# A change to a kernel

A Trainium2 kernel in raw Bass. Each change is traced through the code before it is run; then its result is given, and at the end why.

## The inputs

The reference program's inputs, by name, type and shape:

~~~text
x: float32 [4, 256, 128]
ctx_1024: float32 [4, 256, 128]
mask_BxSxS2_ik0: int32 [4, 256, 256]
L0_xattn_w_q: float32 [128, 128]
L0_xattn_w_k: float32 [128, 128]
L0_xattn_w_v: float32 [128, 128]
L0_xattn_w_o: float32 [128, 128]
L0_xattn_b_o: float32 [128]
L0_ffn_gate_w: float32 [32, 128]
L0_ffn_gate_bias: float32 [32]
L0_ffn_expert_gate: float32 [32, 64, 128]
L0_ffn_expert_up: float32 [32, 64, 128]
L0_ffn_expert_down: float32 [32, 128, 64]
L0_ffn_shared_gate: float32 [128, 128]
L0_ffn_shared_up: float32 [128, 128]
L0_ffn_shared_down: float32 [128, 128]
~~~

## The kernel

This version passes the check below. Parts that the changes do not touch are left out, as marked.

~~~python
from contextlib import ExitStack
import numpy as np
import concourse.bass as bass
from concourse import mybir
F32 = mybir.dt.float32
F32R = mybir.dt.float32r
BF16 = mybir.dt.bfloat16
I32 = mybir.dt.int32
ALU = mybir.AluOpType
ACT = mybir.ActivationFunctionType
AX = mybir.AxisListType
P = 128
B, S, D = 4, 256, 128
H, DK = 16, 8
T = B * S
NC = T // P
QC = S // P
PAIRS = H // 2
PARTS = 3
BLOCKS = 6
STACK = BLOCKS * DK
STACKM = STACK + PARTS
HALFP = P // 2
VW = 32
VSLOT = VW // 2
E, I = 32, 64
NG, GE = 4, 8
TOPK = 8
FF = E * I + 2 * I
NI = FF // P
HALF = T // 2
HC = HALF // P
MASKED = -float(2**30)
QSCALE = float(1.0 / np.sqrt(np.float32(DK)))
EPS = 1e-5
ROUTED_SCALING = 2.5
FILL = -3.0e38
TAKEN = 3.0e38
PART_RING = 4
LAG = 2
AHEAD = 12
SPANS = [(0, S), (S, S), (2 * S, 2 * S)]
def build(nc, x, ctxT, wqT, wkT, wvT, woT, bo, maskq, maskT, gwT, gbias, wgT, wuT, wdT,
          ident, identb, sel, ones, qk_dram, m_dram, outT):
    with ExitStack() as ctx:
        def sb(name, shape, dt):
            return ctx.enter_context(nc.sbuf_tensor(name, shape, dt))
        def sb_twice(first, then):
            with ExitStack() as early:
                before = [early.enter_context(nc.sbuf_tensor(*t)) for t in first]
            return before, [sb(*t) for t in then]
        def psum(name, shape, dt=F32):
            return ctx.enter_context(nc.psum_tensor(name, shape, dt))
        def sem(name):
            return ctx.enter_context(nc.semaphore(name))
# ... lines 56 to 74 left out
        xnT = sb("xnT", [P, T], F32)
        stack = sb("stack", [P, PAIRS, 2, T], BF16)
        vs = sb("vs", [P, NC, H, VW], F32)
        def vs_of(u):
            return vs[:, :, :, :].rearrange("p c (g u j) w -> p (c g) u j w", u=2, j=4)[:, :, u]
        top = sb("top", [P, B, QC, H], F32)
        top_rest = sb("top_rest", [P, QC, H], F32)
        ntop = sb("ntop", [P, QC, PARTS, H], BF16)
# ... lines 83 to 86 left out
             ("hidh", [P, PART_RING, HALF], F32R), ("hidl", [P, PART_RING, HALF], F32R)])
        (ctxT_sb, qp, kp, rest_q, rest_k, wq_sb, wk_sb, wv_sb), (wdh, wdl, eneg, wparts) = sb_twice(
            [("ctxT_sb", [P, T], F32), ("qp", [P, PARTS, T], BF16), ("kp", [P, PARTS, T], BF16),
             ("rest_q", [P, HALF], F32), ("rest_k", [P, HALF], F32),
             ("wq_sb", [P, P], F32), ("wk_sb", [P, P], F32), ("wv_sb", [P, P], F32)],
            [("wdh", [P, NI, D], F32R), ("wdl", [P, NI, D], F32R), ("eneg", [P, T], F32),
             ("wparts", [P, NC, PARTS, E], BF16)])
# ... lines 94 to 109 left out
        w_sb = sb("w_sb", [P, FF], F32)
        wgh = sb("wgh", [P, FF], F32R)
        wgl = sb("wgl", [P, FF], F32R)
        wuh = sb("wuh", [P, FF], F32R)
        wul = sb("wul", [P, FF], F32R)
        m_flat = m_sb[:, :, :, :, :].rearrange("p a b c k -> p (a b c k)")
        wd_sb = m_flat[:, 0:FF].bitcast(F32).rearrange("p (c d) -> p c d", d=D)
# ... lines 117 to 136 left out
        t_ps = psum("t_ps", [P, 2, 512])
# ... lines 138 to 143 left out
        d_mq = [sem(f"loaded_maskq{b}") for b in range(B)]
        d_mt = [sem(f"loaded_maskT{b}") for b in range(B)]
        d_gw, d_gb, d_wg, d_wu, d_wd, d_sel, d_ones = (sem(f"loaded_{n}") for n in ("gw", "gb", "wg", "wu", "wd", "sel", "ones"))
        q_out = [sem(f"q_parts_in_dram{i}") for i in range(len(SPANS))]
        k_out = [sem(f"k_parts_in_dram{i}") for i in range(len(SPANS))]
        stack_in = [sem(f"stacks_loaded{i}") for i in range(len(SPANS))]
        m_out = [sem(f"maxima_in_dram{b}") for b in range(B)]
        m_in = [sem(f"maxima_loaded{b}") for b in range(B)]
        pool_set = sem("pool_set")
# ... lines 153 to 160 left out
        k_ps, q_ps = sem("k_ps"), sem("q_ps")
        k_high, q_high = sem("k_high"), sem("q_high")
        k_rest, q_rest = sem("k_rest"), sem("q_rest")
        k_low, q_low = sem("k_low"), sem("q_low")
        v_ps = sem("v_ps")
# ... lines 166 to 184 left out
        w_rounded = sem("w_rounded")
# ... lines 186 to 194 left out
        wd_split = sem("wd_split")
        down_done = sem("down_done")
        yT_ready = sem("yT_ready")
        stored = sem("stored")
        uses = [("xnT", 0), ("xnT", 1), ("ntop", 0), ("xnT", 2)]
        for b in range(B):
            if b == B - 1:
                uses += [("eneg", 0)]
# ... lines 203 to 211 left out
        def use(*key):
            return uses.index(tuple(key))
        pair_col = [(b, p) for b in range(B) for p in range(PAIRS)]
        NP = len(pair_col)
        def span_of(b):
            return min(b, 2)
        block = ctx.enter_context(nc.Block())
        @block.sync
        def _(sp):
# ... lines 221 to 224 left out
            sp.dma_start(ctxT_sb[:, 0:S], ctxT[:, 0:S]).then_inc(d_ctx, 16)
            sp.dma_start(id_sb[:, :], ident).then_inc(d_id, 16)
            sp.dma_start(wq_sb[:, :], wqT).then_inc(d_wq, 16)
            sp.dma_start(x_sb[:, QC:NC, :], xv[:, QC:NC, :]).then_inc(d_xrest, 16)
            def to_dram(which, parts, i, part, count, block, times, out):
                t0, n = SPANS[i]
                src = parts[:, part:part + count, t0:t0 + n]
                if times > 1:
                    src = src.broadcast_to([P, times, n])
                sp.dma_start(qk_dram[block:block + count * times, :, which, t0:t0 + n].rearrange("c r t -> r c t"),
                             src).then_inc(out, 16)
            def k_to_dram(i):
                sp.wait_ge(k_low, i + 1)
                for block, count in ((0, 3), (3, 2), (5, 1)):
                    to_dram(1, kp, i, 0, count, block, 1, k_out[i])
            def q_to_dram(i):
                sp.wait_ge(q_high, 2 * i + 1)
                to_dram(0, qp, i, 0, 1, 0, 3, q_out[i])
                sp.wait_ge(q_high, 2 * i + 2)
                to_dram(0, qp, i, 1, 1, 3, 2, q_out[i])
                sp.wait_ge(q_low, i + 1)
                to_dram(0, qp, i, 2, 1, 5, 1, q_out[i])
            def stacks_back(i):
                t0, n = SPANS[i]
                sp.wait_ge(k_out[i], 48)
                sp.wait_ge(q_out[i], 48)
                src = qk_dram.rearrange("c (d j p) w t -> j (c d) (p w) t", d=DK, j=2)
                for j in range(2):
                    sp.dma_start(stack[HALFP * j:HALFP * j + STACK, :, :, t0:t0 + n].rearrange("r p w t -> r (p w) t"),
                                 src[j, :, :, t0:t0 + n]).then_inc(stack_in[i], 16)
            sp.dma_start(wv_sb[:, :], wvT).then_inc(d_wv, 16)
            sp.dma_start(idb_sb[:, :], identb).then_inc(d_idb, 16)
            k_to_dram(0)
            sp.dma_start(ctxT_sb[:, S:T], ctxT[:, S:T]).then_inc(d_ctxrest, 16)
# ... lines 259 to 261 left out
            k_to_dram(1)
            q_to_dram(1)
            stacks_back(1)
            for b in range(B):
                sp.wait_ge(ntopT_ready, b + 1)
                sp.dma_start(m_dram[b], ntopT[:, b % 2, :]).then_inc(m_out[b], 16)
                sp.wait_ge(m_out[b], 16)
                src = m_dram[b].rearrange("(c p j) t -> j c p t", c=PARTS, j=2)
                for j in range(2):
                    sp.dma_start(stack[HALFP * j + STACK:HALFP * j + STACKM, :, 0, b * S:(b + 1) * S],
                                 src[j]).then_inc(m_in[b], 16)
                if b == 0:
                    k_to_dram(2)
                    q_to_dram(2)
                    stacks_back(2)
            for f in range(2):
                sp.wait_ge(yT_ready, f + 1)
                sp.dma_start(outT[:, f * HALF:(f + 1) * HALF], yT[:, f * HALF:(f + 1) * HALF]).then_inc(stored, 16)
            sp.wait_ge(stored, 32)
        @block.gpsimd
        def _(pool):
# ... lines 283 to 310 left out
            for c in range(NC):
                last = nc.gpsimd.tensor_tensor(xb_sb[:, c, :], x_sb[:, c, :], bo_sb[:, :], ALU.add)
            last.then_inc(bo_added, 1)
            pool.wait_ge(stack_in[len(SPANS) - 1], 32)
            pool.dma_start(w_sb[:, :], wgT).then_inc(d_wg, 16)
            pool.wait_ge(biasq_ready, B)
            pool.wait_ge(biast_ready, B)
            pool.dma_start(wd_sb[:, :, :], wdT.rearrange("(c p) d -> p c d", p=P)).then_inc(d_wd, 16)
# ... lines 319 to 323 left out
            def rstd2_step(b):
                pool.wait_ge(var2_ready, b + 1)
                cs = slice(QC * b, QC * b + QC)
                nc.gpsimd.tensor_tensor(rstd2[:, cs], vareps2[:, cs], minus_half[:, cs], ALU.pow).then_inc(rstd2_ready, 1)
            for r, (hi, lo) in enumerate(((wgh, wgl), (wuh, wul))):
                pool.wait_ge(w_rounded, r + 1)
                nc.gpsimd.tensor_tensor(lo[:, :], w_sb[:, :], hi[:, :].bitcast(F32), ALU.subtract).then_inc(w_split, 1)
                if r == 0:
                    pool.wait_ge(w_split, 1)
                    pool.dma_start(w_sb[:, :], wuT).then_inc(d_wu, 16)
                    rstd2_step(0)
            rstd2_step(1)
            pool.wait_ge(wd_split, 1)
            nc.gpsimd.tensor_tensor(wdl[:, :, :], wd_sb[:, :, :], wdh[:, :, :].bitcast(F32),
                                    ALU.subtract).then_inc(wd_split, 1)
            rstd2_step(2)
            for k in range(2 * NI):
# ... lines 341 to 346 left out
        def _(pe):
            def m_use(*key):
                n = use(*key)
                if n:
                    pe.wait_ge(m_read, n)
            def k_proj(i):
                t0, n = SPANS[i]
                if i:
                    pe.wait_ge(d_ctxrest, 16)
                    pe.wait_ge(k_rest, i)
                nc.tensor.matmul(t_ps[:, 0, 0:n], wk_sb[:, :], ctxT_sb[:, t0:t0 + n],
                                 start=True, stop=True).then_inc(k_ps, 1)
            def x_transposes(i):
                t0, n = SPANS[i]
                m_use("xnT", i)
                pe.wait_ge(xn_ready, (t0 + n) // P)
                for c in range(n // P):
                    last = nc.tensor.transpose(m_ps[:, c * P:(c + 1) * P], xn[:, t0 // P + c, :], id_sb[:, :])
                last.then_inc(m_written, 1)
            def q_proj(i):
                t0, n = SPANS[i]
                pe.wait_ge(xnT_ready, i + 1)
                if i:
                    pe.wait_ge(q_rest, i)
                nc.tensor.matmul(t_ps[:, 1, 0:n], wq_sb[:, :], xnT[:, t0:t0 + n],
                                 start=True, stop=True).then_inc(q_ps, 1)
            def v_proj(i):
                pe.wait_ge(v_ready if i else d_wv, 2 * i if i else 16)
                for c in range(4):
                    last = nc.tensor.matmul(o_ps[:, c * P:(c + 1) * P],
                                            ctxT_sb[:, (4 * i + c) * P:(4 * i + c + 1) * P], wv_sb[:, :],
                                            start=True, stop=True)
                last.then_inc(v_ps, 1)
            def scores(n):
                b, p = pair_col[n]
                t0 = b * S
                r = 2 * (n % 2)
                if n >= 2:
                    pe.wait_ge(top_ready, n - 1)
                if p == 0:
                    pe.wait_ge(biasq_ready, b + 1)
                    pe.wait_ge(stack_in[span_of(b)], 32)
                for j in range(2):
                    nc.tensor.matmul(s_ps[:, r + j, :], idb_sb[:, :], biasq[:, b, :, :],
                                     start=True, stop=False, skip_group_check=True)
                for c in range(QC):
                    for j in range(2):
                        rows = slice(HALFP * j, HALFP * j + STACK)
                        last = nc.tensor.matmul(s_ps[:, r + j, c * S:(c + 1) * S],
                                                stack[rows, p, 0, t0 + c * P:t0 + (c + 1) * P],
                                                stack[rows, p, 1, t0:t0 + S],
                                                start=False, stop=True, skip_group_check=True)
                last.then_inc(s_ready, 1)
            def scores_t(n):
                b, p = pair_col[n]
                t0 = b * S
                if n == 0:
                    pe.wait_ge(k_rest, len(SPANS))
                    pe.wait_ge(q_rest, len(SPANS))
                    pe.wait_ge(d_ones, 32)
                if p == 0:
                    pe.wait_ge(biast_ready, b + 1)
                    pe.wait_ge(m_in[b], 32)
                for j in range(2):
                    if n >= 1:
                        pe.wait_ge(p_ready, 2 * n - 1 + j)
                    nc.tensor.matmul(t_ps[:, j, :], idb_sb[:, :], biast[:, b, :, :],
                                     start=True, stop=False, skip_group_check=True)
                    rows = slice(HALFP * j, HALFP * j + STACKM)
                    for c in range(QC):
                        last = nc.tensor.matmul(t_ps[:, j, c * S:(c + 1) * S],
                                                stack[rows, p, 1, t0 + c * P:t0 + (c + 1) * P],
                                                stack[rows, p, 0, t0:t0 + S],
                                                start=False, stop=True, skip_group_check=True)
                    last.then_inc(t_ready, 1)
            def pv(q):
                b, g, u = q // 4, q // 2 % 2, q % 2
                pe.wait_ge(p_ready, 4 * q + 4)
                if q == 0:
                    pe.wait_ge(v_ready, 4)
                    pe.wait_ge(pool_set, 2)
                if b >= 1 and u == 0:
                    pe.wait_ge(oT_ready, 2 * (b - 1) + g + 1)
                for c in range(QC):
                    for j in range(4):
                        n = 2 * q + j // 2
                        last = nc.tensor.matmul(o_ps[VW * j:VW * (j + 1), g * S:(g + 1) * S],
                                                vs[:, QC * b + c, 8 * g + 4 * u + j, :],
                                                prob[:, n % 4, j % 2, c, :],
                                                start=(u == 0 and c == 0), stop=(u == 1 and c == QC - 1),
                                                skip_group_check=True)
                last.then_inc(pv_done, 1)
            def ntop_transpose(b):
                m_use("ntop", b)
                pe.wait_ge(ntop_ready, b + 1)
                for c in range(QC):
                    last = nc.tensor.transpose(m_psb[0:PARTS * H, c * P:(c + 1) * P], ntop[:, c, :, :], idb_sb[:, :])
                last.then_inc(m_written, 1)
            def o_transpose(b, half):
                m_use("o", b, half)
                pe.wait_ge(oT_ready, 2 * b + half + 1)
                for c in range(QC):
                    last = nc.tensor.transpose(m_ps[:, c * P:(c + 1) * P], oT[:, half, c * P:(c + 1) * P], id_sb[:, :])
                last.then_inc(m_written, 1)
            def on_transpose(b):
                m_use("on", b)
                pe.wait_ge(o_ready, 2 * b + 2)
                for c in range(QC):
                    last = nc.tensor.transpose(m_ps[:, c * P:(c + 1) * P], o_sb[:, QC * b + c, :], id_sb[:, :])
                last.then_inc(m_written, 1)
# ... lines 457 to 465 left out
            def xn2_transpose(b):
                m_use("xn2T", b)
                pe.wait_ge(xn2_ready, b + 1)
                for c in range(QC):
                    last = nc.tensor.transpose(m_ps[:, c * P:(c + 1) * P], xn2[:, QC * b + c, :], id_sb[:, :])
                last.then_inc(m_written, 1)
# ... lines 472 to 495 left out
            def y_bank(f):
                return o_ps if f == 0 else m_ps
# ... lines 498 to 533 left out
            def down(k):
                f, i = divmod(k, NI)
                pe.wait_ge(hidh_ready, k + 1)
                if k == 0:
                    pe.wait_ge(wd_split, 2)
                out, h, l = y_bank(f)[:, :], hidh[:, k % PART_RING, :], hidl[:, k % PART_RING, :]
                nc.tensor.matmul(out, wdh[:, i, :], h, start=False, stop=False, skip_group_check=True)
                nc.tensor.matmul(out, wdl[:, i, :], h, start=False, stop=False, skip_group_check=True)
# ... lines 542 to 557 left out
            for n in range(AHEAD):
                scores(n)
                if n == PAIRS + 1:
                    ntop_transpose(0)
                    x_transposes(2)
                    q_proj(2)
            v_proj(1)
            for n in range(NP):
                b, p = pair_col[n]
                if n + AHEAD < NP:
                    scores(n + AHEAD)
                scores_t(n)
                if n >= 2 and n % 2 == 0:
                    pv(n // 2 - 1)
                if (b, p) == (B - 1, 0):
                    eneg_transpose(0)
# ... lines 574 to 599 left out
                    steps[k]()
        @block.scalar
        def _(act):
            def high_part(i, ps, bank, parts, high, scale):
                t0, n = SPANS[i]
                act.wait_ge(ps, i + 1)
                nc.scalar.activation(parts[:, 0, t0:t0 + n], t_ps[:, bank, 0:n], ACT.Copy, scale=scale).then_inc(high, 1)
            def mid_part(i, parts, high, rest_ready, rest):
                t0, n = SPANS[i]
                act.wait_ge(rest_ready, i + 1)
                nc.scalar.activation(parts[:, 1, t0:t0 + n], rest[:, 0:n], ACT.Copy).then_inc(high, 1)
            def v_copy(i):
                act.wait_ge(v_ps, i + 1)
                for u in range(2):
                    src = o_ps[:, :].rearrange("p (c u j d) -> p c u j d", u=2, j=4, d=DK)[:, :, u]
                    nc.scalar.activation(vs_of(u)[:, 8 * i:8 * i + 8, :, u * VSLOT:u * VSLOT + DK], src,
                                         ACT.Copy).then_inc(v_ready, 1)
            def xnT_copy(i):
                t0, n = SPANS[i]
                act.wait_ge(m_written, use("xnT", i) + 1)
                nc.scalar.activation(xnT[:, t0:t0 + n], m_ps[:, 0:n], ACT.Copy).then_inc(m_read, 1)
                act.wait_ge(m_read, use("xnT", i) + 1)
                act.sem_inc(xnT_ready, 1)
            def ntopT_copy(b):
                act.wait_ge(m_written, use("ntop", b) + 1)
                if b >= 2:
                    act.wait_ge(m_out[b - 2], 16)
                nc.scalar.activation(ntopT[:, b % 2, :], m_psb[0:PARTS * H, 0:S], ACT.Copy).then_inc(m_read, 1)
                act.wait_ge(m_read, use("ntop", b) + 1)
                act.sem_inc(ntopT_ready, 1)
            def exp(n):
                if n >= 4:
                    act.wait_ge(pv_done, (n - 4) // 2 + 1)
                for j in range(2):
                    act.wait_ge(t_ready, 2 * n + j + 1)
                    nc.scalar.activation(prob[:, n % 4, j, :, :].rearrange("p c q -> p (c q)"), t_ps[:, j, :],
                                         ACT.Exp).then_inc(p_ready, 1)
            def oT_copy(h):
                act.wait_ge(pv_done, 2 * h + 2)
                if h >= 2:
                    act.wait_ge(m_written, use("o", h // 2 - 1, h % 2) + 1)
                nc.scalar.activation(oT[:, h % 2, :], o_ps[:, h % 2 * S:(h % 2 + 1) * S], ACT.Copy).then_inc(oT_ready, 1)
            def onT_copy(b):
                act.wait_ge(m_written, use("on", b) + 1)
                nc.scalar.activation(onT[:, :], m_ps[:, 0:S], ACT.Copy).then_inc(m_read, 1)
                act.wait_ge(m_read, use("on", b) + 1)
                act.sem_inc(onT_ready, 1)
            def xh_copy(b):
                act.wait_ge(m_written, use("xn2T", b) + 1)
                nc.scalar.activation(xh[:, b * S:(b + 1) * S], m_ps[:, 0:S], ACT.Copy).then_inc(xh_ready, 1)
            def eneg_step(b):
                act.wait_ge(m_written, use("logit", b) + 1)
                nc.scalar.activation(eneg[0:E, b * S:(b + 1) * S], m_ps[0:E, 0:S], ACT.Exp, scale=-1.0).then_inc(m_read, 1)
                act.wait_ge(m_read, use("logit", b) + 1)
                act.sem_inc(eneg_ready, 1)
            def wT_copy(f):
                act.wait_ge(m_written, use("wT", f) + 1)
                nc.scalar.activation(wT[:, f * HALF:(f + 1) * HALF], m_psb[0:PARTS * E, 0:HALF], ACT.Copy).then_inc(m_read, 1)
                act.wait_ge(m_read, use("wT", f) + 1)
                act.sem_inc(wT_ready, 1)
            def w_high(r):
                act.wait_ge((d_wg, d_wu)[r], 16)
                nc.scalar.activation((wgh, wuh)[r][:, :], w_sb[:, :], ACT.Copy).then_inc(w_rounded, 1)
            def silu(k):
                act.wait_ge(g_ready, k + 1)
                if k >= 3:
                    act.wait_ge(gu_ready, k - 2)
                nc.scalar.activation(gate[:, k % 3, :], s_ps[:, k % 2, :], ACT.Silu).then_inc(gate_ready, 1)
            def hidden_high(k):
                act.wait_ge(hid_ready, k + 1)
                if k >= PART_RING:
                    act.wait_ge(down_done, k - PART_RING + 1)
                nc.scalar.activation(hidh[:, k % PART_RING, :], hid[:, k % 3, :], ACT.Copy).then_inc(hidh_ready, 1)
            def wd_high():
                for i in range(len(SPANS)):
                    act.wait_ge(q_out[i], 48)
                    act.wait_ge(k_out[i], 48)
                act.wait_ge(v_ps, 2)
                act.wait_ge(d_wd, 16)
                nc.scalar.activation(wdh[:, :, :], wd_sb[:, :, :], ACT.Copy).then_inc(wd_split, 1)
            def y_copy(f):
                act.wait_ge(down_done, (f + 1) * NI)
                bank = o_ps if f == 0 else m_ps
                nc.scalar.activation(yT[:, f * HALF:(f + 1) * HALF], bank[:, :], ACT.Copy).then_inc(yT_ready, 1)
            def k_high_part(i):
                high_part(i, k_ps, 0, kp, k_high, 1.0)
            def k_mid_part(i):
                mid_part(i, kp, k_high, k_rest, rest_k)
            def q_high_part(i):
                high_part(i, q_ps, 1, qp, q_high, QSCALE)
            def q_mid_part(i):
                mid_part(i, qp, q_high, q_rest, rest_q)
            for i in range(2):
                k_high_part(i)
                k_mid_part(i)
# ... lines 695 to 703 left out
            for j in range(2):
                act.dma_start(stack[HALFP * j + STACK:HALFP * j + STACKM, :, 1, :],
                              ones.rearrange("c (p t) -> c p t", p=PAIRS)).then_inc(d_ones, 16)
            k_high_part(2)
            ntopT_copy(0)
            xnT_copy(2)
            k_mid_part(2)
            q_high_part(2)
            q_mid_part(2)
            v_copy(1)
            for n in range(NP):
                b, p = pair_col[n]
                exp(n)
                if n >= 4 and n % 4 == 0:
                    oT_copy(n // 4 - 1)
                if n == 6:
                    w_high(0)
                if n == 12:
                    w_high(1)
                if n == 14:
                    wd_high()
                if b >= 1 and p == 2:
                    onT_copy(b - 1)
                if p == 4 and b + 1 < B:
# ... lines 728 to 746 left out
        def _(dve):
            chain = [0]
            def link(ins):
                chain[0] += 1
                ins.then_inc(dve_step, 1)
                dve.wait_ge(dve_step, chain[0])
            def bias_q(b):
                dve.wait_ge(d_mq[b], 16)
                link(nc.vector.tensor_scalar(biasq[:, b, :, :], mq_sb[:, b, :, :], 0.0, MASKED,
                                             ALU.is_equal, ALU.mult))
                dve.sem_inc(biasq_ready, 1)
            def keys_left(b):
                if b >= 2:
                    dve.wait_ge(biasq_ready, b + 1)
                cs = slice(QC * b, QC * b + QC)
                link(nc.vector.tensor_reduce(top_bias[:, cs], biasq[:, b, :, :], AX.X, ALU.max))
                link(nc.vector.tensor_scalar(any_key[:, cs], top_bias[:, cs], MASKED, None, ALU.is_gt))
            def moments(a, e, src, st, mv, ve, ready):
                for c in range(a, e):
                    last = nc.vector.bn_stats(st[:, c, :], src[:, c, :])
                link(last)
                for c in range(a, e):
                    last = nc.vector.bn_aggr(mv[:, c, :], st[:, c, :])
                link(last)
                nc.vector.tensor_scalar(ve[:, a:e], mv[:, a:e, 1], EPS, None, ALU.add).then_inc(ready, 1)
            def normalise(i):
                a, e = SPANS[i][0] // P, sum(SPANS[i]) // P
                dve.wait_ge(rstd_ready, min(i, 1) + 1)
                link(nc.vector.tensor_tensor(rs[:, a:e], rstd[:, a:e], any_key[:, a:e], ALU.mult))
                for c in range(a, e):
                    nc.vector.tensor_scalar(xn[:, c, :], x_sb[:, c, :], mean_var[:, c, 0:1], rs[:, c:c + 1],
                                            ALU.subtract, ALU.mult).then_inc(xn_ready, 1)
            def rest_step(i, bank, parts, high, rest_ready, rest, scale):
                t0, n = SPANS[i]
                dve.wait_ge(high, 2 * i + 1)
                nc.vector.scalar_tensor_tensor(out=rest[:, 0:n], in0=t_ps[:, bank, 0:n], scalar=scale,
                                               in1=parts[:, 0, t0:t0 + n], op0=ALU.mult,
                                               op1=ALU.subtract).then_inc(rest_ready, 1)
            def low_step(i, parts, high, rest_ready, rest, low):
                t0, n = SPANS[i]
                dve.wait_ge(high, 2 * i + 2)
                dve.wait_ge(rest_ready, i + 1)
                nc.vector.tensor_tensor(parts[:, 2, t0:t0 + n], rest[:, 0:n], parts[:, 1, t0:t0 + n],
                                        ALU.subtract).then_inc(low, 1)
            def row_max(n):
                b, p = pair_col[n]
                r = 2 * (n % 2)
                dve.wait_ge(s_ready, n + 1)
                nc.vector.tensor_reduce(top[:, b, :, 2 * p:2 * p + 2].rearrange("q c j -> q j c"),
                                        s_ps[:, r:r + 2, :].rearrange("q j (c k) -> q j c k", c=QC),
                                        AX.X, ALU.max).then_inc(top_ready, 1)
            def minus_top(b):
                dve.wait_ge(top_ready, PAIRS * (b + 1))
                if b >= 1:
                    dve.wait_ge(m_written, use("ntop", b - 1) + 1)
                link(nc.vector.tensor_scalar(ntop[:, :, 0, :], top[:, b, :, :], -1.0, None, ALU.mult))
                link(nc.vector.scalar_tensor_tensor(out=top_rest[:, :, :], in0=top[:, b, :, :], scalar=-1.0,
                                                    in1=ntop[:, :, 0, :], op0=ALU.mult, op1=ALU.subtract))
                link(nc.vector.tensor_copy(ntop[:, :, 1, :], top_rest[:, :, :]))
                nc.vector.tensor_tensor(ntop[:, :, 2, :], top_rest[:, :, :], ntop[:, :, 1, :],
                                        ALU.subtract).then_inc(ntop_ready, 1)
# ... lines 808 to 826 left out
            def x1_moments(b):
                moments(QC * b, QC * b + QC, x1, stats2, mean_var2, vareps2, var2_ready)
            def normalise2(b):
                dve.wait_ge(rstd2_ready, b + 1)
                for c in range(QC * b, QC * b + QC):
                    last = nc.vector.tensor_scalar(xn2[:, c, :], x1[:, c, :], mean_var2[:, c, 0:1],
                                                   rstd2[:, c:c + 1], ALU.subtract, ALU.mult)
                last.then_inc(xn2_ready, 1)
            def xl_step(b):
                dve.wait_ge(xh_ready, b + 1)
                t = slice(b * S, (b + 1) * S)
                link(nc.vector.tensor_tensor(xl[:, t], m_ps[:, 0:S], xh[:, t].bitcast(F32), ALU.subtract))
                dve.sem_inc(m_read, 1)
                dve.sem_inc(xl_ready, 1)
# ... lines 841 to 855 left out
                def best_of_groups():
                    for c in chunks:
                        for g in range(NG):
                            last = nc.vector.max(gtop[:, c, g, :], choice[:, c, g * GE:(g + 1) * GE])
                    link(last)
                def group_scores():
                    link(nc.vector.tensor_tensor(gscore[:, cs, 0:NG], gtop[:, cs, :, 0], gtop[:, cs, :, 1], ALU.add))
                    for c in chunks:
                        last = nc.vector.max(gbest[:, c, :], gscore[:, c, :])
                    link(last)
                    link(nc.vector.tensor_copy(gtake[:, cs, 0:2], gbest[:, cs, 0:2]))
# ... lines 867 to 881 left out
                def chosen_scores():
                    link(nc.vector.scalar_tensor_tensor(out=wsel[:, cs, :], in0=eleft[:, cs, :], scalar=TAKEN,
                                                        in1=score[:, cs, :], op0=ALU.is_equal, op1=ALU.mult))
                    link(nc.vector.tensor_reduce(wsum[:, cs], wsel[:, cs, :], AX.X, ALU.add))
                    link(nc.vector.tensor_scalar(wsum[:, cs], wsum[:, cs], 1e-20, None, ALU.add))
                    link(nc.vector.reciprocal(winv[:, cs], wsum[:, cs]))
# ... lines 888 to 893 left out
                def weight_parts():
                    link(nc.vector.tensor_copy(parts[:, :, 1, :], wrest[:, cs, :]))
                    nc.vector.tensor_tensor(parts[:, :, 2, :], wrest[:, cs, :], parts[:, :, 1, :],
                                            ALU.subtract).then_inc(wparts_ready, 1)
                return [scores_step, best_of_groups, group_scores, chosen_groups, chosen_experts, chosen_scores,
                        weights, weight_parts]
            def hidden(k):
# ... lines 901 to 912 left out
                dve.wait_ge(wb_ready, f * (NI - 1) + i + 1)
                nc.vector.tensor_tensor(hid[:, k % 3, :], t_ps[:, k % 2, :], gu[:, k % 2, :], ALU.mult).then_inc(hid_ready, 1)
            def k_rest_step(i):
                rest_step(i, 0, kp, k_high, k_rest, rest_k, 1.0)
            def k_low_step(i):
                low_step(i, kp, k_high, k_rest, rest_k, k_low)
            def q_rest_step(i):
                rest_step(i, 1, qp, q_high, q_rest, rest_q, QSCALE)
            def q_low_step(i):
                low_step(i, qp, q_high, q_rest, rest_q, q_low)
            dve.wait_ge(d_x, 16)
            moments(0, QC, x_sb, stats, mean_var, vareps, var_ready)
            bias_q(0)
# ... lines 926 to 939 left out
            q_low_step(1)
            for n in range(PAIRS):
                row_max(n)
            minus_top(0)
            for b in range(2, B):
                keys_left(b)
            normalise(2)
            k_rest_step(2)
            row_max(PAIRS)
            k_low_step(2)
            q_rest_step(2)
            q_low_step(2)
            row_max(PAIRS + 1)
            row_max(PAIRS + 2)
            row_max(PAIRS + 3)
            for n in range(NP):
                b, p = pair_col[n]
                if n + AHEAD < NP:
# ... lines 958 to 981 left out
_OUT = "outT"
def kernel(**inputs):
# ... lines 984 to 988 left out
    def in_turn(w):
        return w.reshape(2, 4, 2, DK, D).transpose(0, 2, 1, 3, 4).reshape(D, D)
    def by_feature(w):
        return in_turn(w).reshape(PAIRS, 2, DK, D).transpose(3, 2, 1, 0).reshape(D, D)
# ... lines 993 to 1019 left out
    args = [nc.dram_tensor(k, v.shape, mybir.dt.from_np(v.dtype), kind="ExternalInput").ap()
            for k, v in arrays.items()]
    scratch = [nc.dram_tensor("qk_blocks", [BLOCKS, P, 2, T], BF16, kind="Internal").ap(),
               nc.dram_tensor("maxima", [B, PARTS * H, S], BF16, kind="Internal").ap()]
    out = nc.dram_tensor(_OUT, [D, T], F32, kind="ExternalOutput").ap()
# ... lines 1025 to 1028 left out
~~~

## The check

Each version is built for the chip and then run in the instruction-level simulator with its race detector on. The run must end, and the outputs must be finite and agree with the reference within bounds. A version can fail by a data race, a semaphore race, a deadlock, NaN or inf, wrong values, a read of memory that it has not written, or a refusal by the build. The simulator fills memory that was never written with NaN and refuses most reads of bytes that still belong to an earlier tile.

## Change 1, to the kernel above

~~~diff
--- before.py
+++ after.py
@@ -38,8 +38,10 @@
 TAKEN = 3.0e38
 PART_RING = 4
 LAG = 2
+PIECES = 4
 AHEAD = 12
-SPANS = [(0, S), (S, S), (2 * S, 2 * S)]
+KSPANS = [(0, S), (S, S), (2 * S, 2 * S)]
+QSPANS = [(b * S, S) for b in range(B)]
 def build(nc, x, ctxT, wqT, wkT, wvT, woT, bo, maskq, maskT, gwT, gbias, wgT, wuT, wdT,
           ident, identb, sel, ones, qk_dram, m_dram, outT):
     with ExitStack() as ctx:
@@ -87,7 +89,7 @@
              ("hidh", [P, PART_RING, HALF], F32R), ("hidl", [P, PART_RING, HALF], F32R)])
         (ctxT_sb, qp, kp, rest_q, rest_k, wq_sb, wk_sb, wv_sb), (wdh, wdl, eneg, wparts) = sb_twice(
             [("ctxT_sb", [P, T], F32), ("qp", [P, PARTS, T], BF16), ("kp", [P, PARTS, T], BF16),
-             ("rest_q", [P, HALF], F32), ("rest_k", [P, HALF], F32),
+             ("rest_q", [P, 2, S], F32), ("rest_k", [P, HALF], F32),
              ("wq_sb", [P, P], F32), ("wk_sb", [P, P], F32), ("wv_sb", [P, P], F32)],
             [("wdh", [P, NI, D], F32R), ("wdl", [P, NI, D], F32R), ("eneg", [P, T], F32),
              ("wparts", [P, NC, PARTS, E], BF16)])
@@ -144,9 +146,9 @@
         d_mq = [sem(f"loaded_maskq{b}") for b in range(B)]
         d_mt = [sem(f"loaded_maskT{b}") for b in range(B)]
         d_gw, d_gb, d_wg, d_wu, d_wd, d_sel, d_ones = (sem(f"loaded_{n}") for n in ("gw", "gb", "wg", "wu", "wd", "sel", "ones"))
-        q_out = [sem(f"q_parts_in_dram{i}") for i in range(len(SPANS))]
-        k_out = [sem(f"k_parts_in_dram{i}") for i in range(len(SPANS))]
-        stack_in = [sem(f"stacks_loaded{i}") for i in range(len(SPANS))]
+        q_out = [sem(f"q_parts_in_dram{b}") for b in range(B)]
+        k_out = [sem(f"k_parts_in_dram{i}") for i in range(len(KSPANS))]
+        stack_in = [sem(f"stacks_loaded{b}") for b in range(B)]
         m_out = [sem(f"maxima_in_dram{b}") for b in range(B)]
         m_in = [sem(f"maxima_loaded{b}") for b in range(B)]
         pool_set = sem("pool_set")
@@ -196,7 +198,7 @@
         down_done = sem("down_done")
         yT_ready = sem("yT_ready")
         stored = sem("stored")
-        uses = [("xnT", 0), ("xnT", 1), ("ntop", 0), ("xnT", 2)]
+        uses = [("xnT", 0), ("xnT", 1), ("ntop", 0), ("xnT", 2), ("xnT", 3)]
         for b in range(B):
             if b == B - 1:
                 uses += [("eneg", 0)]
@@ -214,7 +216,11 @@
         pair_col = [(b, p) for b in range(B) for p in range(PAIRS)]
         NP = len(pair_col)
         def span_of(b):
-            return min(b, 2)
+            return min(b, len(KSPANS) - 1)
+        def k_place(i):
+            return t_ps[:, 0, 0:KSPANS[i][1]]
+        def q_place(b):
+            return t_ps[:, 0 if b == B - 1 else 1, 0:S]
         block = ctx.enter_context(nc.Block())
         @block.sync
         def _(sp):
@@ -226,8 +232,8 @@
             sp.dma_start(id_sb[:, :], ident).then_inc(d_id, 16)
             sp.dma_start(wq_sb[:, :], wqT).then_inc(d_wq, 16)
             sp.dma_start(x_sb[:, QC:NC, :], xv[:, QC:NC, :]).then_inc(d_xrest, 16)
-            def to_dram(which, parts, i, part, count, block, times, out):
-                t0, n = SPANS[i]
+            def to_dram(which, parts, span, part, count, block, times, out):
+                t0, n = span
                 src = parts[:, part:part + count, t0:t0 + n]
                 if times > 1:
                     src = src.broadcast_to([P, times, n])
@@ -236,22 +242,22 @@
             def k_to_dram(i):
                 sp.wait_ge(k_low, i + 1)
                 for block, count in ((0, 3), (3, 2), (5, 1)):
-                    to_dram(1, kp, i, 0, count, block, 1, k_out[i])
+                    to_dram(1, kp, KSPANS[i], 0, count, block, 1, k_out[i])
             def q_to_dram(i):
                 sp.wait_ge(q_high, 2 * i + 1)
-                to_dram(0, qp, i, 0, 1, 0, 3, q_out[i])
+                to_dram(0, qp, QSPANS[i], 0, 1, 0, 3, q_out[i])
                 sp.wait_ge(q_high, 2 * i + 2)
-                to_dram(0, qp, i, 1, 1, 3, 2, q_out[i])
+                to_dram(0, qp, QSPANS[i], 1, 1, 3, 2, q_out[i])
                 sp.wait_ge(q_low, i + 1)
-                to_dram(0, qp, i, 2, 1, 5, 1, q_out[i])
-            def stacks_back(i):
-                t0, n = SPANS[i]
-                sp.wait_ge(k_out[i], 48)
-                sp.wait_ge(q_out[i], 48)
+                to_dram(0, qp, QSPANS[i], 2, 1, 5, 1, q_out[i])
+            def stacks_back(b):
+                t0, n = QSPANS[b]
+                sp.wait_ge(k_out[span_of(b)], 48)
+                sp.wait_ge(q_out[b], 48)
                 src = qk_dram.rearrange("c (d j p) w t -> j (c d) (p w) t", d=DK, j=2)
                 for j in range(2):
                     sp.dma_start(stack[HALFP * j:HALFP * j + STACK, :, :, t0:t0 + n].rearrange("r p w t -> r (p w) t"),
-                                 src[j, :, :, t0:t0 + n]).then_inc(stack_in[i], 16)
+                                 src[j, :, :, t0:t0 + n]).then_inc(stack_in[b], 16)
             sp.dma_start(wv_sb[:, :], wvT).then_inc(d_wv, 16)
             sp.dma_start(idb_sb[:, :], identb).then_inc(d_idb, 16)
             k_to_dram(0)
@@ -262,6 +268,7 @@
             k_to_dram(1)
             q_to_dram(1)
             stacks_back(1)
+            k_to_dram(2)
             for b in range(B):
                 sp.wait_ge(ntopT_ready, b + 1)
                 sp.dma_start(m_dram[b], ntopT[:, b % 2, :]).then_inc(m_out[b], 16)
@@ -271,9 +278,9 @@
                     sp.dma_start(stack[HALFP * j + STACK:HALFP * j + STACKM, :, 0, b * S:(b + 1) * S],
                                  src[j]).then_inc(m_in[b], 16)
                 if b == 0:
-                    k_to_dram(2)
-                    q_to_dram(2)
-                    stacks_back(2)
+                    for late in range(2, B):
+                        q_to_dram(late)
+                        stacks_back(late)
             for f in range(2):
                 sp.wait_ge(yT_ready, f + 1)
                 sp.dma_start(outT[:, f * HALF:(f + 1) * HALF], yT[:, f * HALF:(f + 1) * HALF]).then_inc(stored, 16)
@@ -311,7 +318,7 @@
             for c in range(NC):
                 last = nc.gpsimd.tensor_tensor(xb_sb[:, c, :], x_sb[:, c, :], bo_sb[:, :], ALU.add)
             last.then_inc(bo_added, 1)
-            pool.wait_ge(stack_in[len(SPANS) - 1], 32)
+            pool.wait_ge(stack_in[B - 1], 32)
             pool.dma_start(w_sb[:, :], wgT).then_inc(d_wg, 16)
             pool.wait_ge(biasq_ready, B)
             pool.wait_ge(biast_ready, B)
@@ -326,14 +333,14 @@
                 cs = slice(QC * b, QC * b + QC)
                 nc.gpsimd.tensor_tensor(rstd2[:, cs], vareps2[:, cs], minus_half[:, cs], ALU.pow).then_inc(rstd2_ready, 1)
             for r, (hi, lo) in enumerate(((wgh, wgl), (wuh, wul))):
-                pool.wait_ge(w_rounded, r + 1)
+                pool.wait_ge(w_rounded, PIECES * (r + 1))
                 nc.gpsimd.tensor_tensor(lo[:, :], w_sb[:, :], hi[:, :].bitcast(F32), ALU.subtract).then_inc(w_split, 1)
                 if r == 0:
                     pool.wait_ge(w_split, 1)
                     pool.dma_start(w_sb[:, :], wuT).then_inc(d_wu, 16)
                     rstd2_step(0)
             rstd2_step(1)
-            pool.wait_ge(wd_split, 1)
+            pool.wait_ge(wd_split, PIECES)
             nc.gpsimd.tensor_tensor(wdl[:, :, :], wd_sb[:, :, :], wdh[:, :, :].bitcast(F32),
                                     ALU.subtract).then_inc(wd_split, 1)
             rstd2_step(2)
@@ -350,25 +357,27 @@
                 if n:
                     pe.wait_ge(m_read, n)
             def k_proj(i):
-                t0, n = SPANS[i]
+                t0, n = KSPANS[i]
                 if i:
                     pe.wait_ge(d_ctxrest, 16)
                     pe.wait_ge(k_rest, i)
-                nc.tensor.matmul(t_ps[:, 0, 0:n], wk_sb[:, :], ctxT_sb[:, t0:t0 + n],
+                nc.tensor.matmul(k_place(i), wk_sb[:, :], ctxT_sb[:, t0:t0 + n],
                                  start=True, stop=True).then_inc(k_ps, 1)
             def x_transposes(i):
-                t0, n = SPANS[i]
+                t0, n = QSPANS[i]
                 m_use("xnT", i)
                 pe.wait_ge(xn_ready, (t0 + n) // P)
                 for c in range(n // P):
                     last = nc.tensor.transpose(m_ps[:, c * P:(c + 1) * P], xn[:, t0 // P + c, :], id_sb[:, :])
                 last.then_inc(m_written, 1)
             def q_proj(i):
-                t0, n = SPANS[i]
+                t0, n = QSPANS[i]
                 pe.wait_ge(xnT_ready, i + 1)
-                if i:
+                if i == B - 1:
+                    pe.wait_ge(k_rest, len(KSPANS))
+                elif i:
                     pe.wait_ge(q_rest, i)
-                nc.tensor.matmul(t_ps[:, 1, 0:n], wq_sb[:, :], xnT[:, t0:t0 + n],
+                nc.tensor.matmul(q_place(i), wq_sb[:, :], xnT[:, t0:t0 + n],
                                  start=True, stop=True).then_inc(q_ps, 1)
             def v_proj(i):
                 pe.wait_ge(v_ready if i else d_wv, 2 * i if i else 16)
@@ -385,7 +394,7 @@
                     pe.wait_ge(top_ready, n - 1)
                 if p == 0:
                     pe.wait_ge(biasq_ready, b + 1)
-                    pe.wait_ge(stack_in[span_of(b)], 32)
+                    pe.wait_ge(stack_in[b], 32)
                 for j in range(2):
                     nc.tensor.matmul(s_ps[:, r + j, :], idb_sb[:, :], biasq[:, b, :, :],
                                      start=True, stop=False, skip_group_check=True)
@@ -401,8 +410,8 @@
                 b, p = pair_col[n]
                 t0 = b * S
                 if n == 0:
-                    pe.wait_ge(k_rest, len(SPANS))
-                    pe.wait_ge(q_rest, len(SPANS))
+                    pe.wait_ge(k_rest, len(KSPANS))
+                    pe.wait_ge(q_rest, B)
                     pe.wait_ge(d_ones, 32)
                 if p == 0:
                     pe.wait_ge(biast_ready, b + 1)
@@ -535,7 +544,7 @@
                 f, i = divmod(k, NI)
                 pe.wait_ge(hidh_ready, k + 1)
                 if k == 0:
-                    pe.wait_ge(wd_split, 2)
+                    pe.wait_ge(wd_split, PIECES + 1)
                 out, h, l = y_bank(f)[:, :], hidh[:, k % PART_RING, :], hidl[:, k % PART_RING, :]
                 nc.tensor.matmul(out, wdh[:, i, :], h, start=False, stop=False, skip_group_check=True)
                 nc.tensor.matmul(out, wdl[:, i, :], h, start=False, stop=False, skip_group_check=True)
@@ -559,14 +568,19 @@
                 scores(n)
                 if n == PAIRS + 1:
                     ntop_transpose(0)
+                if n == PAIRS + 2:
+                    v_proj(1)
                     x_transposes(2)
                     q_proj(2)
-            v_proj(1)
+                    x_transposes(3)
+                    q_proj(3)
             for n in range(NP):
                 b, p = pair_col[n]
-                if n + AHEAD < NP:
+                if n >= 1 and n + AHEAD < NP:
                     scores(n + AHEAD)
                 scores_t(n)
+                if n == 0:
+                    scores(AHEAD)
                 if n >= 2 and n % 2 == 0:
                     pv(n // 2 - 1)
                 if (b, p) == (B - 1, 0):
@@ -600,12 +614,12 @@
                     steps[k]()
         @block.scalar
         def _(act):
-            def high_part(i, ps, bank, parts, high, scale):
-                t0, n = SPANS[i]
+            def high_part(i, ps, place, span, parts, high, scale):
+                t0, n = span
                 act.wait_ge(ps, i + 1)
-                nc.scalar.activation(parts[:, 0, t0:t0 + n], t_ps[:, bank, 0:n], ACT.Copy, scale=scale).then_inc(high, 1)
-            def mid_part(i, parts, high, rest_ready, rest):
-                t0, n = SPANS[i]
+                nc.scalar.activation(parts[:, 0, t0:t0 + n], place, ACT.Copy, scale=scale).then_inc(high, 1)
+            def mid_part(i, span, parts, high, rest_ready, rest):
+                t0, n = span
                 act.wait_ge(rest_ready, i + 1)
                 nc.scalar.activation(parts[:, 1, t0:t0 + n], rest[:, 0:n], ACT.Copy).then_inc(high, 1)
             def v_copy(i):
@@ -615,7 +629,7 @@
                     nc.scalar.activation(vs_of(u)[:, 8 * i:8 * i + 8, :, u * VSLOT:u * VSLOT + DK], src,
                                          ACT.Copy).then_inc(v_ready, 1)
             def xnT_copy(i):
-                t0, n = SPANS[i]
+                t0, n = QSPANS[i]
                 act.wait_ge(m_written, use("xnT", i) + 1)
                 nc.scalar.activation(xnT[:, t0:t0 + n], m_ps[:, 0:n], ACT.Copy).then_inc(m_read, 1)
                 act.wait_ge(m_read, use("xnT", i) + 1)
@@ -657,9 +671,11 @@
                 nc.scalar.activation(wT[:, f * HALF:(f + 1) * HALF], m_psb[0:PARTS * E, 0:HALF], ACT.Copy).then_inc(m_read, 1)
                 act.wait_ge(m_read, use("wT", f) + 1)
                 act.sem_inc(wT_ready, 1)
-            def w_high(r):
-                act.wait_ge((d_wg, d_wu)[r], 16)
-                nc.scalar.activation((wgh, wuh)[r][:, :], w_sb[:, :], ACT.Copy).then_inc(w_rounded, 1)
+            def w_high(r, i):
+                if i == 0:
+                    act.wait_ge((d_wg, d_wu)[r], 16)
+                c = slice(i * FF // PIECES, (i + 1) * FF // PIECES)
+                nc.scalar.activation((wgh, wuh)[r][:, c], w_sb[:, c], ACT.Copy).then_inc(w_rounded, 1)
             def silu(k):
                 act.wait_ge(g_ready, k + 1)
                 if k >= 3:
@@ -670,25 +686,27 @@
                 if k >= PART_RING:
                     act.wait_ge(down_done, k - PART_RING + 1)
                 nc.scalar.activation(hidh[:, k % PART_RING, :], hid[:, k % 3, :], ACT.Copy).then_inc(hidh_ready, 1)
-            def wd_high():
-                for i in range(len(SPANS)):
-                    act.wait_ge(q_out[i], 48)
-                    act.wait_ge(k_out[i], 48)
-                act.wait_ge(v_ps, 2)
-                act.wait_ge(d_wd, 16)
-                nc.scalar.activation(wdh[:, :, :], wd_sb[:, :, :], ACT.Copy).then_inc(wd_split, 1)
+            def wd_high(i):
+                if i == 0:
+                    for out in q_out + k_out:
+                        act.wait_ge(out, 48)
+                    act.wait_ge(v_ps, 2)
+                    act.wait_ge(d_wd, 16)
+                c = slice(i * FF // PIECES, (i + 1) * FF // PIECES)
+                nc.scalar.activation(wdh[:, :, :].rearrange("p c d -> p (c d)")[:, c],
+                                     wd_sb[:, :, :].rearrange("p c d -> p (c d)")[:, c], ACT.Copy).then_inc(wd_split, 1)
             def y_copy(f):
                 act.wait_ge(down_done, (f + 1) * NI)
                 bank = o_ps if f == 0 else m_ps
                 nc.scalar.activation(yT[:, f * HALF:(f + 1) * HALF], bank[:, :], ACT.Copy).then_inc(yT_ready, 1)
             def k_high_part(i):
-                high_part(i, k_ps, 0, kp, k_high, 1.0)
+                high_part(i, k_ps, k_place(i), KSPANS[i], kp, k_high, 1.0)
             def k_mid_part(i):
-                mid_part(i, kp, k_high, k_rest, rest_k)
+                mid_part(i, KSPANS[i], kp, k_high, k_rest, rest_k)
             def q_high_part(i):
-                high_part(i, q_ps, 1, qp, q_high, QSCALE)
+                high_part(i, q_ps, q_place(i), QSPANS[i], qp, q_high, QSCALE)
             def q_mid_part(i):
-                mid_part(i, qp, q_high, q_rest, rest_q)
+                mid_part(i, QSPANS[i], qp, q_high, q_rest, rest_q[:, i % 2, :])
             for i in range(2):
                 k_high_part(i)
                 k_mid_part(i)
@@ -705,23 +723,26 @@
                 act.dma_start(stack[HALFP * j + STACK:HALFP * j + STACKM, :, 1, :],
                               ones.rearrange("c (p t) -> c p t", p=PAIRS)).then_inc(d_ones, 16)
             k_high_part(2)
+            k_mid_part(2)
             ntopT_copy(0)
+            v_copy(1)
             xnT_copy(2)
-            k_mid_part(2)
             q_high_part(2)
+            xnT_copy(3)
             q_mid_part(2)
-            v_copy(1)
+            q_high_part(3)
+            q_mid_part(3)
             for n in range(NP):
                 b, p = pair_col[n]
                 exp(n)
                 if n >= 4 and n % 4 == 0:
                     oT_copy(n // 4 - 1)
-                if n == 6:
-                    w_high(0)
-                if n == 12:
-                    w_high(1)
-                if n == 14:
-                    wd_high()
+                if 6 <= n < 6 + PIECES:
+                    w_high(0, n - 6)
+                if 14 <= n < 14 + PIECES:
+                    w_high(1, n - 14)
+                if 18 <= n < 18 + PIECES:
+                    wd_high(n - 18)
                 if b >= 1 and p == 2:
                     onT_copy(b - 1)
                 if p == 4 and b + 1 < B:
@@ -770,20 +791,20 @@
                 link(last)
                 nc.vector.tensor_scalar(ve[:, a:e], mv[:, a:e, 1], EPS, None, ALU.add).then_inc(ready, 1)
             def normalise(i):
-                a, e = SPANS[i][0] // P, sum(SPANS[i]) // P
+                a, e = QSPANS[i][0] // P, sum(QSPANS[i]) // P
                 dve.wait_ge(rstd_ready, min(i, 1) + 1)
                 link(nc.vector.tensor_tensor(rs[:, a:e], rstd[:, a:e], any_key[:, a:e], ALU.mult))
                 for c in range(a, e):
                     nc.vector.tensor_scalar(xn[:, c, :], x_sb[:, c, :], mean_var[:, c, 0:1], rs[:, c:c + 1],
                                             ALU.subtract, ALU.mult).then_inc(xn_ready, 1)
-            def rest_step(i, bank, parts, high, rest_ready, rest, scale):
-                t0, n = SPANS[i]
+            def rest_step(i, place, span, parts, high, rest_ready, rest, scale):
+                t0, n = span
                 dve.wait_ge(high, 2 * i + 1)
-                nc.vector.scalar_tensor_tensor(out=rest[:, 0:n], in0=t_ps[:, bank, 0:n], scalar=scale,
+                nc.vector.scalar_tensor_tensor(out=rest[:, 0:n], in0=place, scalar=scale,
                                                in1=parts[:, 0, t0:t0 + n], op0=ALU.mult,
                                                op1=ALU.subtract).then_inc(rest_ready, 1)
-            def low_step(i, parts, high, rest_ready, rest, low):
-                t0, n = SPANS[i]
+            def low_step(i, span, parts, high, rest_ready, rest, low):
+                t0, n = span
                 dve.wait_ge(high, 2 * i + 2)
                 dve.wait_ge(rest_ready, i + 1)
                 nc.vector.tensor_tensor(parts[:, 2, t0:t0 + n], rest[:, 0:n], parts[:, 1, t0:t0 + n],
@@ -913,13 +934,13 @@
                 dve.wait_ge(wb_ready, f * (NI - 1) + i + 1)
                 nc.vector.tensor_tensor(hid[:, k % 3, :], t_ps[:, k % 2, :], gu[:, k % 2, :], ALU.mult).then_inc(hid_ready, 1)
             def k_rest_step(i):
-                rest_step(i, 0, kp, k_high, k_rest, rest_k, 1.0)
+                rest_step(i, k_place(i), KSPANS[i], kp, k_high, k_rest, rest_k, 1.0)
             def k_low_step(i):
-                low_step(i, kp, k_high, k_rest, rest_k, k_low)
+                low_step(i, KSPANS[i], kp, k_high, k_rest, rest_k, k_low)
             def q_rest_step(i):
-                rest_step(i, 1, qp, q_high, q_rest, rest_q, QSCALE)
+                rest_step(i, q_place(i), QSPANS[i], qp, q_high, q_rest, rest_q[:, i % 2, :], QSCALE)
             def q_low_step(i):
-                low_step(i, qp, q_high, q_rest, rest_q, q_low)
+                low_step(i, QSPANS[i], qp, q_high, q_rest, rest_q[:, i % 2, :], q_low)
             dve.wait_ge(d_x, 16)
             moments(0, QC, x_sb, stats, mean_var, vareps, var_ready)
             bias_q(0)
@@ -940,18 +961,21 @@
             q_low_step(1)
             for n in range(PAIRS):
                 row_max(n)
+                if n == 1:
+                    k_rest_step(2)
+                if n == 3:
+                    k_low_step(2)
             minus_top(0)
+            row_max(PAIRS)
             for b in range(2, B):
                 keys_left(b)
-            normalise(2)
-            k_rest_step(2)
-            row_max(PAIRS)
-            k_low_step(2)
+                normalise(b)
             q_rest_step(2)
             q_low_step(2)
-            row_max(PAIRS + 1)
-            row_max(PAIRS + 2)
-            row_max(PAIRS + 3)
+            q_rest_step(3)
+            q_low_step(3)
+            for n in range(PAIRS + 1, AHEAD):
+                row_max(n)
             for n in range(NP):
                 b, p = pair_col[n]
                 if n + AHEAD < NP:
~~~

### Trace

1. Hunks in order.
   - Constants: `PIECES = 4`; `SPANS` becomes `KSPANS` (3 spans) and `QSPANS` (4 spans of 256).
   - `rest_q` becomes `[P, 2, S]`.
   - `q_out` and `stack_in` have B entries; `uses` gains `("xnT", 3)`.
   - `k_place` and `q_place` are new; q 3 goes to `t_ps` bank 0.
   - SP: `to_dram` takes a span, `stacks_back(b)` is per batch, `k_to_dram(2)` moves before the maxima loop, and q 2 and q 3 follow the maxima of batch 0.
   - Pool: the waits become `stack_in[B - 1]`, `PIECES * (r + 1)` and `PIECES`.
   - PE: projections per span, `q_proj(3)` on `k_rest`, waits 4 for `q_rest` and `PIECES + 1` for `wd_split`, `v_proj(1)` moved, `scores(AHEAD)` after `scores_t(0)`.
   - ACT: places and spans, weight copies in quarters, new order of late copies.
   - DVE: `k_rest_step(2)` and `k_low_step(2)` sit among the row maxima, `normalise(2)` and `normalise(3)` are separate, and q 2 and q 3 steps precede `row_max(9)`.

2. Space of the reused region, in bytes per partition. Early: ctxT_sb 0-4096, qp to 10240, kp to 16384, rest_q to 18432, rest_k to 20480, wq to 20992, wk to 21504, wv to 22016. `rest_q` is 2*256*4 = 2048, as before. Later: wdh 0-8704, wdl to 17408, eneg to 21504, wparts to 23040. No total changes.

3. Does `q_proj(3)` overwrite bank 0 while k 2 is still read? It waits `k_rest` at 3. That increment comes from `k_rest_step(2)`, which itself waits `k_high` at 5, the ACT read of the same bank. Both readers are finished. `q_proj(2)` writes bank 1 after `q_rest` 2. Then `scores_t(0)` waits `k_rest` 3 and `q_rest` 4, so both banks are free. The skill's PSUM page warns of collisions per bank and quadrant. Here ACT reads bank 0 for q 3 before DVE does (`q_high` 7), and DVE's read for q 2 is in bank 1.

4. `rest_q` slots: q 2 uses slot 0 and q 3 slot 1. `q_rest_step(2)` waits `q_high` 5. ACT issues high 0, mid 0, high 1, mid 1, high 2, each incrementing on completion, so mid 0's read is done. `q_rest_step(3)` waits 7, past mid 1. ACT order for the new ones is high 2 (5), mid 2 (6), high 3 (7), mid 3 (8); the DVE waits are 5, 6, 7, 8. DVE's own earlier low steps read the slots well before, with `link` waits on `dve_step` in between, and the q 2/q 3 waits also lie behind long cross-engine chains. The counts agree.

5. The m_ps sequence is xnT 0, xnT 1, ntop 0, xnT 2, xnT 3 = uses 0 to 4. PE transposes ntop 0 after `scores(9)`, then xnT 2 (waits `m_read` 3) and xnT 3 (waits 4) after `scores(10)`. ACT copies ntop 0 (`m_written` 3, `m_read` 3), xnT 2 (4, 4), xnT 3 (5, 5). `xnT_ready` reaches 3, then 4. `xn_ready` needs 6 and 8; `normalise(2)` and `normalise(3)` give two each. `any_key` for batch b comes from `keys_left(b)` immediately before, ended by a link.

6. Can the new order form a cycle?
   - DVE stops after `row_max(1)` for `k_high` 5; ACT's `k_high_part(2)` needs `k_ps` 3. `k_proj(2)` is called in left-out PE lines; no call follows in the printed loop, and those lines are unchanged.
   - `k_mid_part(2)` then gives `k_high` 6 for `k_low_step(2)` after `row_max(3)`, before ACT waits for ntop 0.
   - `minus_top(0)` and `row_max(8)` follow, making `top_ready` 9, exactly what `scores(10)` waits for.
   - PE then runs `v_proj(1)` (`v_ready` 2), and ACT's `v_copy(1)` is satisfied before `xnT_copy(2)`. DVE has both normalises before `q_rest_step(2)`.
   - ACT order `q_high_part(2)`, `xnT_copy(3)`, `q_mid_part(2)`: `x_transposes(3)` on PE needs only `m_read` 4 and `xn_ready` 8. Next `q_proj(3)` unblocks `q_high_part(3)`.
   - `scores(11)` needs `top_ready` 10 from `row_max(9)`, after the q 3 steps, which PE has already fed. The chain runs forward throughout.

7. SP: `k_to_dram(2)` waits `k_low` 3, which needs scores up to 3 and hence only `stack_in[0]`. `scores(8)` needs `stack_in[1]`, already issued. Then `ntopT_ready` 1, then q 2, stacks 2, q 3, stacks 3. `span_of(2)` = `span_of(3)` = 2, so both wait `k_out[2]` at 48; `q_out[b]` gets three DMAs, full count 48. `stack_in[b]` gets 32. Each wait is for the whole total, so the DMA page's warning about partial counts is respected. DRAM columns 512:768 and 768:1024 are disjoint between `stacks_back(2)` and `q_to_dram(3)`.

8. `scores(12)` after `scores_t(0)`: does `scores_t(0)` need anything behind `row_max(12)`? Besides `k_rest` 3, which `q_proj(3)` already waited for, it needs `q_rest` 4, `m_in[0]`, `d_ones` and `biast_ready` 1. The first three come earlier; the producer of `biast_ready` is not printed. The PE then waits `top_ready` 11, from `row_max(10)`, before DVE's main loop. `scores(16)` runs at n = 4 with `stack_in[2]`.

9. Quarters: 2176/4 = 544, edges 0, 544, 1088, 1632, 2176, covering everything. w_high(0) runs at n = 6..9, w_high(1) at 14..17, wd_high at 18..21. Pool waits `w_rounded` 4, subtracts, waits `w_split` 1, loads wu, then does `rstd2_step(0)`. Could the later increments starve rstd2? Batch 0's x1 follows `onT_copy(0)` at n = 10, after n = 9. Batch 1's follows n = 18, after w_high(1,3) at n = 17. Batch 2's follows n = 26, after n = 21. ACT therefore never waits for a step that stands behind its own later piece.

10. `wd_split`: four from ACT, pool waits 4 and adds the fifth, PE waits 5. Only ACT can satisfy the wait for 4. Any reader of `w_rounded` in the left-out gate_up lines cannot be judged.

11. Reuse hazards with finer spans. wdh covers ctxT_sb and part of qp: `wd_high(0)` waits all seven out semaphores and `v_ps` 2. Pool's wdl over qp, kp and rest_q slot 0 follows that. eneg covers rest_q slot 1, wq and wk. Its write follows the logits on PE, behind `q_proj(3)` and DVE's later routing inputs, which stand behind `q_low_step(3)`. v_proj(1) reads ctxT columns 512 up, and PE already took `d_ctxrest` in k_proj.

12. Operands: `rest_q[:, i % 2, :]` is a two-dimensional view sliced again `[:, 0:n]`, n = 256; the flattened wdh and wd_sb views are contiguous. DVE's rest step has only one PSUM input, `place`. Two semaphores more than before is small growth.

13. Weighing: no fault follows from printed lines. The riskiest new access is `q_proj(3)` into bank 0, closed by `pe.wait_ge(k_rest, len(KSPANS))`; next is the ACT/DVE/PE interleaving of step 6, which runs forward. The remaining risk lies in left-out lines. The forecast is a pass.

Verdict before the run: it passes the check (chance of passing: 88 in 100).

### Result

The version passed the check.

## Why change 1 passed

A near version failed with a data race:

~~~text
PsumBankConflict: PSUM bank conflict (core 0): PE WRITE(t_ps) and the earlier DVE READ(t_ps) both use PSUM bank 5, partitions 0-31, and nothing orders them: the earlier instruction is DVE instruction #64 and engine PE is only synchronized with DVE instructions through #63.
[cut]
~~~

From that version to this one:

~~~diff
--- before.py
+++ after.py
@@ -221,5 +221,5 @@
             return t_ps[:, 0, 0:KSPANS[i][1]]
         def q_place(b):
-            return t_ps[:, 1, b % 2 * S:(b % 2 + 1) * S]
+            return t_ps[:, 0 if b == B - 1 else 1, 0:S]
         block = ctx.enter_context(nc.Block())
         @block.sync
@@ -374,6 +374,8 @@
                 t0, n = QSPANS[i]
                 pe.wait_ge(xnT_ready, i + 1)
-                if i >= 2:
-                    pe.wait_ge(q_rest, i - 1)
+                if i == B - 1:
+                    pe.wait_ge(k_rest, len(KSPANS))
+                elif i:
+                    pe.wait_ge(q_rest, i)
                 nc.tensor.matmul(q_place(i), wq_sb[:, :], xnT[:, t0:t0 + n],
                                  start=True, stop=True).then_inc(q_ps, 1)
~~~

The easiest place to break was the reuse of the two `t_ps` banks by four q projections. The passing version gives q 3 bank 0 and holds it with `pe.wait_ge(k_rest, len(KSPANS))`. The third `k_rest` increment comes from `k_rest_step(2)`, the DVE read of bank 0, which itself waits for the ACT read through `k_high` 5. For q 1 and q 2 in bank 1, `pe.wait_ge(q_rest, i)` waits for the DVE read of the previous q.

The near version kept every q in bank 1, alternating halves, and waited only `q_rest` at `i - 1`, from i = 2. So q 3 waited only for the read of q 1, and could be written while DVE still read q 2 in the other half. The bytes differ but the bank and partitions are the same. The message says so: PE's write and DVE's read of `t_ps` share PSUM bank 5, with PE synchronized one DVE instruction short. The message names neither instruction, but the two versions differ only in where q is placed and what `q_proj` waits for, so the pair is a `q_proj` matmul and the preceding `q_rest_step`.

The deciding rule, from the message and the skill's PSUM page, is that two engines must be ordered per bank and quadrant, not per address.

On a chip. No chip run of this version is shown, and a pass in the simulator leaves that open.

The trace in hindsight. The forecast was right. Step 3 decided it: it followed bank 0 through `k_rest` 3 and bank 1 through `q_rest`. In step 12, "Two semaphores more than before" holds, since `q_out` and `stack_in` each grow from three to four. Step 11's "wdh covers ctxT_sb and part of qp" recounts too: 8704 bytes against 4096 and 10240. Its list for `eneg` is incomplete: bytes 17408 to 21504 also cover `rest_k`, at 18432 to 20480. Steps 6, 8, 10 and 11 leaned on left-out lines: the call of `k_proj(2)`, the producer of `biast_ready`, possible readers of `w_rounded`, and the routing order before `eneg`. Step 9's account of the `rstd2` chain also rests on left-out lines between `onT_copy` and `x1_moments`. The pass settles these doubts for the simulator only.

To carry over. When projections are split into more pieces that share PSUM banks, check for each write that the wait covers the last read by another engine of that whole bank and quadrant, even when the pieces use disjoint columns.
